# A change to a kernel

A Trainium2 kernel in raw Bass. Each change is traced through the code before it is run; then its result is given, and at the end why.

## The inputs

From the reference program:

~~~python
kernel_name = 'mk_adaln_ffn_d1_seqx_r4_237bf5'
_drawn_inputs = setup_inputs
def setup_inputs(seed: int=0):
    np.random.seed(seed)
    _w = jnp.asarray
    def _rec_inputs():
        import jax
        import jax.numpy as jnp
        _rk = jax.random.key(seed)
        x = -7.109e-05 + 0.9999 * jax.random.normal(jax.random.fold_in(_rk, 1), (128, 64, 1024), jnp.float32)
        _lenS = 64 - jax.random.randint(jax.random.fold_in(_rk, 7), (128,), 0, max(1, 64 // 4) + 1, jnp.int32)
        _lenS2 = 64 - jax.random.randint(jax.random.fold_in(_rk, 8), (128,), 0, max(1, 64 // 4) + 1, jnp.int32)
        itok_B_0_15 = jax.random.randint(jax.random.fold_in(_rk, 11), (128,), 0, 16, jnp.int32)
        return (x, itok_B_0_15)
    x, itok_B_0_15 = _rec_inputs()
    def _L0_cond_setup():
        import jax, jax.numpy as jnp
        import numpy as np
        B, C, T = (64, 64, 1024)
        S, D = (16, 64)
        key = jax.random.key(seed)
        k1, k2, k3 = jax.random.split(key, 3)
        x = jax.random.normal(k1, (B, C, T), dtype=jnp.float32)
        condition = jax.random.randint(k2, (B,), 0, S, dtype=jnp.int64)
        bound = float(np.sqrt(6.0 / C))
        weights = jax.random.uniform(k3, (S, C, D), dtype=jnp.float32, minval=-bound, maxval=bound)
        return {'x': x, 'condition': condition, 'weights': weights}
    _L0_cond_all = _L0_cond_setup()
    _L0_cond_in = {k: v for k, v in _L0_cond_all.items() if k in ('weights',)}
    del _L0_cond_all
    def _L0_ffn_setup():
        import jax, jax.numpy as jnp
        import numpy as np
        B, S, IN, OUT = (4, 512, 1024, 1024)
        key = jax.random.key(seed)
        k_x, k_w, k_s, k_b = jax.random.split(key, 4)
        x = jax.random.normal(k_x, (B, S, IN), dtype=jnp.float16)
        w_q = jax.random.randint(k_w, (IN, OUT), -128, 128, dtype=jnp.int32).astype(jnp.int8)
        scale = (jax.random.uniform(k_s, (OUT,), dtype=jnp.float32) * 0.02 + 0.001).astype(jnp.float16)
        bias = jax.random.normal(k_b, (OUT,), dtype=jnp.float16)
        return {'x': x, 'w_q': w_q, 'scale': scale, 'bias': bias}
    _L0_ffn_all = _L0_ffn_setup()
    _L0_ffn_in = {k: v for k, v in _L0_ffn_all.items() if k in ('w_q', 'scale', 'bias')}
    del _L0_ffn_all
    return {'x': x, 'itok_B_0_15': itok_B_0_15, 'L0_cond_weights': _L0_cond_in['weights'], 'L0_ffn_w_q': _L0_ffn_in['w_q'], 'L0_ffn_scale': _L0_ffn_in['scale'], 'L0_ffn_bias': _L0_ffn_in['bias']}
def setup_inputs(seed=0):
    import zlib
    import numpy as np
    out = dict(_drawn_inputs(seed))
    spreads = {}
    factors = {}
    for name, (base, spread) in spreads.items():
        noise = np.random.default_rng([zlib.crc32(name.encode()), seed]).standard_normal(out[name].shape)
        drawn = base * np.exp(spread * noise) if base else spread * noise
        out[name] = jnp.asarray(drawn.astype(out[name].dtype))
    for name, factor in factors.items():
        out[name] = (out[name] * factor).astype(out[name].dtype)
    return out
~~~

## The kernel

This version passes the check below.

~~~python
import concourse.bass as bass
from concourse import mybir
from contextlib import ExitStack
def cond_ffn_residual(
    nc: bass.Bass,
    x: bass.AP,
    cond: bass.AP,
    cond_w: bass.AP,
    w_q_words: bass.AP,
    scale: bass.AP,
    bias: bass.AP,
    out: bass.AP,
):
    fp32 = mybir.dt.float32
    fp32r = mybir.dt.float32r
    fp16 = mybir.dt.float16
    int8 = mybir.dt.int8
    int32 = mybir.dt.int32
    ALU = mybir.AluOpType
    ACT = mybir.ActivationFunctionType
    P = 128
    Q = 32
    NQ = P // Q
    B, C, T = x.shape
    _, S, D = cond_w.shape
    O = bias.shape[0]
    BP = P // C
    PAIRS = B // BP
    KT = T // P
    TQ = T // NQ
    NH = 512
    HALVES = O // NH
    SLOTS = 4
    ROUNDS = PAIRS // SLOTS
    TWO = 2
    GP = HALVES * BP
    DMA = 16
    WARM = (5, 16)
    S3_LATE = 4
    WQ_BLOCKS = [(0, 2), (2, 4), (4, KT)]
    WQ_BLOCK_OF = [n for n, (lo, hi) in enumerate(WQ_BLOCKS) for _ in range(lo, hi)]
    GROUPS = [0, 2, 1, 3]
    LAST = PAIRS - 1
    END_PIECES = [slice(0, NH), slice(NH, NH + NH // 2), slice(NH + NH // 2, O)]
    EARLY = 5
    KH = KT // 2
    x_pairs = x.rearrange("(n b) c t -> n (b c) t", b=BP)
    out_pairs = out.rearrange("(n b) d o -> n (b d) o", b=BP)
    wq_tiles = w_q_words.rearrange("(g k t) o -> g t k o", g=NQ, t=Q)
    def rows(b):
        return slice(b * C, (b + 1) * C)
    def cols(h):
        return slice(h * NH, (h + 1) * NH)
    def exists(pair):
        return 0 <= pair < PAIRS if isinstance(pair, int) else True
    def at_least(eng, semaphore, value):
        if not isinstance(value, int) or value > 0:
            eng.wait_ge(semaphore, value)
    ctx = ExitStack()
    with ctx:
        def sb(name, shape, dt):
            return ctx.enter_context(nc.sbuf_tensor(name, shape, dt))
        def pb(name, shape, dt):
            return ctx.enter_context(nc.psum_tensor(name, shape, dt))
        def sem(name):
            return ctx.enter_context(nc.semaphore(name))
        cond_sb = sb("cond_sb", [1, B], int32)
        table = sb("table", [P, S, D], fp32)
        parts = sb("parts", [P, S, 3 * D], fp32r)
        wq_words = sb("wq_words", [P, KT, O // 4], int32)
        wq_sb = wq_words[:, :, :].bitcast(int8)
        w16 = sb("w16", [P, KT, O], fp16)
        w = sb("w", [P, KT, O], fp32r)
        scale_rows = sb("scale_rows", [P, O], fp16)
        one_row = sb("one_row", [P, P], fp16)
        bias_bc = sb("bias_bc", [P, O], fp16)
        table_load = sb("table_load", [P, 1], fp32)
        idle = sb("idle", [P, NH], fp16)
        xq = [sb(f"xq{s}", [P, NQ, TQ], fp32) for s in range(SLOTS)]
        xt = [sb(f"xt{s}", [P, KT, P], fp32) for s in range(TWO)]
        xt_hi = [sb(f"xt_hi{s}", [P, KT, P], fp32r) for s in range(TWO)]
        xt_lo = [sb(f"xt_lo{s}", [P, KT, P], fp32r) for s in range(TWO)]
        gg = [[sb(f"gg{s}_{b}", [P, O], fp32r) for b in range(BP)] for s in range(TWO)]
        cw = [[sb(f"cw{s}_{b}", [P, 2 * D], fp32r) for b in range(BP)] for s in range(TWO)]
        low = sb("low", [P, O], fp32)
        both = [sb(f"both{s}", [P, O], fp32) for s in range(TWO)]
        res = [sb(f"res{s}", [P, O], fp32) for s in range(SLOTS)]
        end_w = [sb(f"end_w_{n}", [P, P], fp32r) for n in ("hi", "lo")]
        end_g = [sb(f"end_g_{n}", [P, O], fp32r) for n in ("hi", "lo")]
        g_ps = [[pb(f"g_ps{s}_{h}", [P, NH], fp32) for h in range(HALVES)] for s in range(TWO)]
        o_ps = [pb(f"o_ps{b}", [P, O], fp32) for b in range(BP)]
        end_ps = g_ps[(LAST - 1) % TWO]
        s_cond = sem("cond_loaded")
        s_table = sem("table_loaded")
        s_scale = sem("scale_loaded")
        s_scale_zero = sem("scale_rows_zeroed")
        s_one = sem("one_row_ready")
        s_scale_ps = sem("scale_spread")
        s_bias = sem("bias_loaded")
        s_wq = [sem(f"wq_loaded{n}") for n in range(len(WQ_BLOCKS))]
        s_w16 = sem("w16_ready")
        s_w = sem("w_ready")
        s_idle = sem("idle_zeroed")
        s_thi = sem("table_high_ready")
        s_tlo = sem("table_low_ready")
        s_xq = [sem(f"xq_loaded{s}") for s in range(SLOTS)]
        s_x = [sem(f"x_loaded{s}") for s in range(SLOTS)]
        s_first = [{n: sem(f"pair{p}_first_half_{n}") for n in ("xt", "xt_hi", "xt_lo")} for p in range(TWO)]
        s_xt = sem("xt_ready")
        s_xthi = sem("xt_hi_ready")
        s_xtlo = sem("xt_lo_ready")
        s_g = sem("g_half_done")
        s_ghi = sem("g_hi_ready")
        s_glo = sem("g_lo_ready")
        s_cw = sem("cw_ready")
        s_o = sem("o_batch_done")
        s_low = sem("low_ready")
        s_both = sem("both_ready")
        s_xb = sem("x_plus_bias_ready")
        s_res = sem("result_ready")
        s_end_zero = sem("end_w_zeroed")
        s_end_w = sem("end_w_ready")
        s_end_hi = sem("end_g_hi_ready")
        s_end_lo = sem("end_g_lo_ready")
        s_end_o = sem("end_half_done")
        s_end_res = sem("end_piece_ready")
        s_last_out = sem("last_pair_half_stored")
        s_out = [sem(f"out_stored{s}") for s in range(SLOTS)]
        block = ctx.enter_context(nc.Block())
        def rounds(eng, period, extra):
            def one(r):
                for s in range(SLOTS):
                    period(r * SLOTS + s, s, r)
            one(0)
            with eng.Fori(1, ROUNDS - 1) as r:
                one(r)
            one(ROUNDS - 1)
            for s in range(extra):
                period(PAIRS + s, s, ROUNDS)
        @block.sync
        def _(sp):
            def pair_of(ap, pair):
                return ap[pair, :, :] if isinstance(pair, int) else (
                    ap[bass.ds(pair, 1), :, :].rearrange("a p t -> (a p) t"))
            def load_group(pair, s, g):
                sp.dma_start(xq[s][g * Q:(g + 1) * Q, :, :],
                             pair_of(x_pairs, pair)[:, g * TQ:(g + 1) * TQ].rearrange("(q c) t -> c q t", q=NQ)
                             ).then_inc(s_xq[s], DMA)
            def load_quarters(pair, s):
                for g in GROUPS:
                    load_group(pair, s, g)
            def load_x(pair, s):
                sp.dma_start(res[s][:, :], pair_of(x_pairs, pair)).then_inc(s_x[s], DMA)
            def load_wq(n, g):
                lo, hi = WQ_BLOCKS[n]
                sp.dma_start(wq_words[g * Q:(g + 1) * Q, lo:hi, :], wq_tiles[g, :, lo:hi, :]).then_inc(s_wq[n], DMA)
            sp.dma_start(scale_rows[0:Q, :], scale.rearrange("(a o) -> a o", a=1).to_broadcast([Q, O])
                         ).then_inc(s_scale, DMA)
            for n in range(TWO):
                for g in (2, 3):
                    load_wq(n, g)
                for g in (2, 3):
                    load_group(n, n, g)
            for g in GROUPS:
                load_wq(2, g)
            for b in range(BP):
                sp.dma_start(table[rows(b), :, :], cond_w).then_inc(s_table, DMA)
            sp.dma_start(cond_sb[:, :], cond.rearrange("(a b) -> a b", a=1)).then_inc(s_cond, DMA)
            load_quarters(2, 2)
            load_quarters(3, 3)
            sp.dma_start(bias_bc[:, :], bias.rearrange("(a o) -> a o", a=1).to_broadcast([P, O])
                         ).then_inc(s_bias, DMA)
            load_x(0, 0)
            def period(pair, s, r):
                if exists(pair + SLOTS):
                    sp.wait_ge(s_xt, pair + 1)
                    load_quarters(pair + SLOTS, s)
                if exists(pair + 1):
                    t = (s + 1) % SLOTS
                    at_least(sp, s_out[t], DMA * (r + (s + 1) // SLOTS))
                    load_x(pair + 1, t)
                if isinstance(pair, int) and pair - 2 >= LAST - 1:
                    if pair - 2 == LAST - 1:
                        for h in range(HALVES):
                            sp.wait_ge(s_res, LAST + h)
                            sp.dma_start(out_pairs[LAST - 1, :, cols(h)], res[(LAST - 1) % SLOTS][:, cols(h)]
                                         ).then_inc(s_last_out, DMA)
                    else:
                        for n, c in enumerate(END_PIECES):
                            sp.wait_ge(s_end_res, n + 1)
                            sp.dma_start(out_pairs[LAST, :, c], res[LAST % SLOTS][:, c]).then_inc(s_last_out, DMA)
                elif exists(pair - 2):
                    t = (s - 2) % SLOTS
                    sp.wait_ge(s_res, pair - 1)
                    sp.dma_start(pair_of(out_pairs, pair - 2), res[t][:, :]).then_inc(s_out[t], DMA)
            rounds(sp, period, 2)
            for s in range(SLOTS):
                sp.wait_ge(s_out[s], DMA * (ROUNDS - (s >= (LAST - 1) % SLOTS)))
            sp.wait_ge(s_last_out, DMA * (HALVES + len(END_PIECES)))
        @block.gpsimd
        def _(pool):
            def take_low(pair, two):
                pool.wait_ge(s_xt, pair + 1)
                pool.wait_ge(s_xthi, pair + 1)
                nc.gpsimd.tensor_tensor(xt_lo[two][:, :, :], xt[two][:, :, :], xt_hi[two][:, :, :].bitcast(fp32),
                                        ALU.subtract).then_inc(s_xtlo, 1)
            def add_both(pair, t, two, c):
                pool.wait_ge(s_xb, pair + 1)
                pool.wait_ge(s_both, BP * (pair + 1))
                nc.gpsimd.tensor_tensor(res[t][:, c], res[t][:, c], both[two][:, c], ALU.add).then_inc(s_res, 1)
            def add_bias(s, r):
                pool.wait_ge(s_x[s], DMA * (r + 1))
                nc.gpsimd.tensor_tensor(res[s][:, :], res[s][:, :], bias_bc[:, :], ALU.add).then_inc(s_xb, 1)
            def first_low(pair, ks):
                if ks.start >= KH:
                    pool.wait_ge(s_xthi, pair + 1)
                else:
                    pool.wait_ge(s_first[pair]["xt_hi"], 1)
                if pair == 0 and ks.start < KH:
                    pool.wait_ge(s_first[0]["xt"], 1)
                else:
                    pool.wait_ge(s_xt, pair + 1)
                nc.gpsimd.tensor_tensor(xt_lo[pair][:, ks, :], xt[pair][:, ks, :], xt_hi[pair][:, ks, :].bitcast(fp32),
                                        ALU.subtract).then_inc(s_xtlo if ks.start >= KH else s_first[pair]["xt_lo"], 1)
            for n in range(2):
                nc.gpsimd.memset(end_w[n][:, :].bitcast(fp32), 0.0).then_inc(s_end_zero, 1)
            first_low(0, slice(0, 2))
            first_low(0, slice(2, KH))
            first_low(0, slice(KH, KT))
            first_low(1, slice(0, 2))
            first_low(1, slice(2, KH))
            first_low(1, slice(KH, KT))
            pool.wait_ge(s_g, HALVES)
            take_low(2, 0)
            pool.wait_ge(s_bias, DMA)
            add_bias(0, 0)
            add_bias(1, 0)
            pool.wait_ge(s_g, HALVES * 2)
            take_low(3, 1)
            add_both(0, 0, 0, slice(0, O))
            add_bias(2, 0)
            pool.wait_ge(s_g, HALVES * 3)
            take_low(4, 0)
            add_both(1, 1, 1, slice(0, O))
            add_bias(3, 0)
            def period(pair, s, r):
                if isinstance(pair, int) and pair < SLOTS:
                    return
                if isinstance(pair, int) and pair - 2 >= LAST - 1:
                    if pair - 2 == LAST - 1:
                        for h in range(HALVES):
                            pool.wait_ge(s_xb, LAST)
                            pool.wait_ge(s_both, BP * (LAST - 1) + BP * (h + 1))
                            nc.gpsimd.tensor_tensor(res[(LAST - 1) % SLOTS][:, cols(h)],
                                                    res[(LAST - 1) % SLOTS][:, cols(h)],
                                                    both[(LAST - 1) % TWO][:, cols(h)], ALU.add).then_inc(s_res, 1)
                    return
                if exists(pair - 2):
                    add_both(pair - 2, (s - 2) % SLOTS, s % TWO, slice(0, O))
                if exists(pair + 1):
                    pool.wait_ge(s_g, HALVES * pair)
                    take_low(pair + 1, (s + 1) % TWO)
                if exists(pair):
                    add_bias(s, r)
            rounds(pool, period, 2)
        @block.scalar
        def _(act):
            def take_high(pair, two):
                act.wait_ge(s_xt, pair + 1)
                nc.scalar.activation(xt_hi[two][:, :, :], xt[two][:, :, :], ACT.Copy).then_inc(s_xthi, 1)
            def pick(pair, two):
                for b in range(BP):
                    c = act.value_load(cond_sb[0:1, bass.ds(pair * BP + b, 1)], min_val=0, max_val=S - 1)
                    nc.scalar.activation(cw[two][b][:, :],
                                         parts[:, bass.ds(c, 1), b * D:(b + 2) * D].bitcast(fp32)
                                         .rearrange("p a d -> p (a d)"), ACT.Copy).then_inc(s_cw, 1)
            def g_high(pair, two, h):
                act.wait_ge(s_g, HALVES * pair + h + 1)
                for b in range(BP):
                    nc.scalar.activation(gg[two][b][rows(b), cols(h)], g_ps[two][h][rows(b), :], ACT.Copy
                                         ).then_inc(s_ghi, 1)
            def widen(k):
                act.wait_ge(s_w16, k + 1)
                nc.scalar.activation(w[:, k, :], w16[:, k, :], ACT.Copy).then_inc(s_w, 1)
            def first_high(pair, h):
                ks = slice(h * KH, (h + 1) * KH)
                if pair == 0 and h == 0:
                    act.wait_ge(s_first[0]["xt"], 1)
                else:
                    act.wait_ge(s_xt, pair + 1)
                nc.scalar.activation(xt_hi[pair][:, ks, :], xt[pair][:, ks, :], ACT.Copy
                                     ).then_inc(s_xthi if h else s_first[pair]["xt_hi"], 1)
            def table_high(at):
                nc.scalar.activation(parts[:, :, at:at + D], table[:, :, :], ACT.Copy).then_inc(s_thi, 1)
            def take_down(pair):
                for b in range(BP):
                    act.wait_ge(s_o, BP * pair + b + 1)
                    at_least(act, s_both, BP * (pair - 1) + b + 1)
                    nc.scalar.activation(low[rows(b), :], o_ps[b][rows(1 - b), :], ACT.Copy).then_inc(s_low, 1)
            for n in range(TWO):
                lo, hi = WQ_BLOCKS[n]
                for g in (0, 1):
                    act.dma_start(wq_words[g * Q:(g + 1) * Q, lo:hi, :], wq_tiles[g, :, lo:hi, :]
                                  ).then_inc(s_wq[n], DMA)
                for g in (0, 1):
                    act.dma_start(xq[n][g * Q:(g + 1) * Q, :, :],
                                  x_pairs[n, :, g * TQ:(g + 1) * TQ].rearrange("(q c) t -> c q t", q=NQ)
                                  ).then_inc(s_xq[n], DMA)
            act.wait_ge(s_idle, 1)
            nc.scalar.activation(table_load[:, :], idle[:, 0:1], ACT.Copy)
            widen(0)
            widen(1)
            first_high(0, 0)
            first_high(0, 1)
            widen(2)
            first_high(1, 0)
            widen(3)
            first_high(1, 1)
            for k in range(KH, KT):
                widen(k)
            act.wait_ge(s_table, BP * DMA)
            table_high(0)
            table_high(2 * D)
            act.wait_ge(s_g, HALVES)
            take_high(2, 0)
            for h in range(HALVES):
                g_high(0, 0, h)
            act.wait_ge(s_thi, 2)
            act.wait_ge(s_tlo, 1)
            act.wait_ge(s_cond, DMA)
            pick(0, 0)
            for h in range(HALVES):
                g_high(1, 1, h)
            pick(1, 1)
            take_down(0)
            take_high(3, 1)
            g_high(2, 0, 0)
            pick(2, 0)
            take_down(1)
            g_high(2, 0, 1)
            def end_high(h):
                act.wait_ge(s_g, HALVES * LAST + h + 1)
                nc.scalar.activation(end_g[0][:, cols(h)], g_ps[LAST % TWO][h][:, :], ACT.Copy).then_inc(s_end_hi, 1)
            def end_pick():
                act.wait_ge(s_end_zero, 2)
                for b in range(BP):
                    c = act.value_load(cond_sb[0:1, LAST * BP + b:LAST * BP + b + 1], min_val=0, max_val=S - 1)
                    for n in range(2):
                        nc.scalar.activation(end_w[n][rows(b), rows(b)],
                                             parts[rows(b), bass.ds(c, 1), n * D:(n + 1) * D].bitcast(fp32)
                                             .rearrange("p a d -> p (a d)"), ACT.Copy).then_inc(s_end_w, 1)
            def end_turn():
                for h in range(HALVES):
                    for b in range(BP):
                        act.wait_ge(s_o, BP * (LAST - 1) + b + 1)
                        act.wait_ge(s_both, BP * (LAST - 1))
                        nc.scalar.activation(low[rows(b), cols(h)], o_ps[b][rows(1 - b), cols(h)], ACT.Copy
                                             ).then_inc(s_low, 1)
                end_high(0)
            def period(pair, s, r):
                if isinstance(pair, int) and pair >= LAST:
                    if pair == LAST:
                        g_high(LAST - 1, (LAST - 1) % TWO, 1)
                        end_pick()
                        end_turn()
                    else:
                        end_high(1)
                    return
                if isinstance(pair, int) and pair < 3:
                    return
                if exists(pair - 1) and not (isinstance(pair, int) and pair == 3):
                    g_high(pair - 1, (s - 1) % TWO, 1)
                if exists(pair + 1):
                    act.wait_ge(s_g, HALVES * pair)
                    take_high(pair + 1, (s + 1) % TWO)
                if exists(pair):
                    act.wait_ge(s_o, BP * (pair - 1))
                    g_high(pair, s % TWO, 0)
                    pick(pair, s % TWO)
                if exists(pair - 1):
                    take_down(pair - 1)
            rounds(act, period, 1)
        @block.vector
        def _(dve):
            nc.vector.memset(idle[:, :], 0.0).then_inc(s_idle, 1)
            nc.vector.memset(scale_rows[Q:2 * Q, :], 0.0).then_inc(s_scale_zero, 1)
            nc.vector.memset(scale_rows[2 * Q:P, :], 0.0).then_inc(s_scale_zero, 1)
            nc.vector.memset(one_row[:, :], 0.0).then_inc(s_one, 1)
            dve.wait_ge(s_one, 1)
            nc.vector.memset(one_row[0:1, :], 1.0).then_inc(s_one, 1)
            def transpose(pair, s, r, two):
                dve.wait_ge(s_xq[s], DMA * NQ * (r + 1))
                nc.vector.transpose(xt[two][:, :, :].rearrange("p j (q c) -> p q j c", c=Q),
                                    xq[s][:, :, :].rearrange("p q (j t) -> p q j t", t=Q)).then_inc(s_xt, 1)
            def g_low(pair, two, h):
                for b in range(BP):
                    dve.wait_ge(s_ghi, GP * pair + BP * h + b + 1)
                    nc.vector.tensor_tensor(gg[two][b][rows(1 - b), cols(h)], g_ps[two][h][rows(b), :],
                                            gg[two][b][rows(b), cols(h)].bitcast(fp32), ALU.subtract
                                            ).then_inc(s_glo, 1)
            def first_turn(h):
                dve.wait_ge(s_xq[0], DMA * NQ)
                nc.vector.transpose(
                    xt[0][:, h * KH:(h + 1) * KH, :].rearrange("p j (q c) -> p q j c", c=Q),
                    xq[0][:, :, h * KH * Q:(h + 1) * KH * Q].rearrange("p q (j t) -> p q j t", t=Q)
                ).then_inc(s_xt if h else s_first[0]["xt"], 1)
            def scale_w(k):
                if k == 0:
                    dve.wait_ge(s_scale_ps, HALVES)
                dve.wait_ge(s_wq[WQ_BLOCK_OF[k]], DMA * NQ)
                nc.vector.tensor_tensor(w16[:, k, :], wq_sb[:, k, :], o_ps[1][:, :], ALU.mult).then_inc(s_w16, 1)
            def add_up(pair, two):
                at_least(dve, s_res, pair - 1)
                for b in range(BP):
                    dve.wait_ge(s_o, BP * pair + b + 1)
                    dve.wait_ge(s_low, BP * pair + b + 1)
                    nc.vector.tensor_tensor(both[two][rows(b), :], o_ps[b][rows(b), :], low[rows(b), :], ALU.add
                                            ).then_inc(s_both, 1)
            scale_w(0)
            scale_w(1)
            first_turn(0)
            first_turn(1)
            scale_w(2)
            transpose(1, 1, 0, 1)
            for k in range(3, KT):
                scale_w(k)
            dve.wait_ge(s_xtlo, 1)
            transpose(2, 2, 0, 0)
            dve.wait_ge(s_table, BP * DMA)
            dve.wait_ge(s_thi, 1)
            nc.vector.tensor_tensor(parts[:, :, D:2 * D], table[:, :, :], parts[:, :, 0:D].bitcast(fp32),
                                    ALU.subtract).then_inc(s_tlo, 1)
            dve.wait_ge(s_xtlo, 2)
            transpose(3, 3, 0, 1)
            for pair in range(TWO):
                for h in range(HALVES):
                    g_low(pair, pair, h)
            add_up(0, 0)
            dve.wait_ge(s_xtlo, 3)
            transpose(4, 0, 1, 0)
            g_low(2, 0, 0)
            add_up(1, 1)
            g_low(2, 0, 1)
            def end_low(h):
                dve.wait_ge(s_end_hi, h + 1)
                nc.vector.tensor_tensor(end_g[1][:, cols(h)], g_ps[LAST % TWO][h][:, :],
                                        end_g[0][:, cols(h)].bitcast(fp32), ALU.subtract).then_inc(s_end_lo, 1)
            def end_sum(h, c):
                end = res[LAST % SLOTS]
                dve.wait_ge(s_xb, PAIRS)
                dve.wait_ge(s_end_o, h + 1)
                nc.vector.tensor_tensor(end[:, c], end_ps[h][:, c.start - h * NH:c.stop - h * NH], end[:, c], ALU.add
                                        ).then_inc(s_end_res, 1)
            def end_turn():
                dve.wait_ge(s_res, LAST - 2)
                for h in range(HALVES):
                    for b in range(BP):
                        dve.wait_ge(s_o, BP * (LAST - 1) + b + 1)
                        dve.wait_ge(s_low, BP * (LAST - 1) + BP * h + b + 1)
                        nc.vector.tensor_tensor(both[(LAST - 1) % TWO][rows(b), cols(h)], o_ps[b][rows(b), cols(h)],
                                                low[rows(b), cols(h)], ALU.add).then_inc(s_both, 1)
                end_low(0)
            def period(pair, s, r):
                if isinstance(pair, int) and pair >= LAST:
                    if pair == LAST:
                        g_low(LAST - 1, (LAST - 1) % TWO, 1)
                        end_turn()
                    else:
                        end_low(1)
                        for c in END_PIECES:
                            end_sum(c.start // NH, c)
                    return
                if isinstance(pair, int) and pair < 3:
                    return
                if exists(pair - 1) and not (isinstance(pair, int) and pair == 3):
                    g_low(pair - 1, (s - 1) % TWO, 1)
                if exists(pair + 2):
                    dve.wait_ge(s_xtlo, pair + 1)
                    transpose(pair + 2, (s + 2) % SLOTS, r + (s + 2) // SLOTS, s % TWO)
                if exists(pair):
                    g_low(pair, s % TWO, 0)
                if exists(pair - 1):
                    add_up(pair - 1, (s - 1) % TWO)
            rounds(dve, period, 1)
        @block.tensor
        def _(pe):
            def product(two, h, k):
                for part in (xt_hi, xt_lo):
                    last = nc.tensor.matmul(g_ps[two][h][:, :], part[two][:, k, :], w[:, k, cols(h)],
                                            start=(k == 0 and part is xt_hi),
                                            stop=(k == KT - 1 and part is xt_lo))
                if k == KT - 1:
                    last.then_inc(s_g, 1)
            def stage2(two, h, ks=range(KT)):
                for k in ks:
                    product(two, h, k)
            def keep_warm(count):
                for _ in range(count):
                    nc.tensor.matmul(o_ps[0][:, cols(0)], idle[:, 0:P], idle[:, :], start=True, stop=True)
            def first_part(pair, part, k):
                for h in range(HALVES):
                    nc.tensor.matmul(g_ps[pair][h][:, :], part[pair][:, k, :], w[:, k, cols(h)],
                                     start=(k == 0 and part is xt_hi), stop=False)
            def first_blocks(pair, k):
                pe.wait_ge(s_w, k + 1)
                for h in range(HALVES):
                    product(pair, h, k)
            def spread_scale():
                pe.wait_ge(s_scale, DMA)
                pe.wait_ge(s_scale_zero, 2)
                pe.wait_ge(s_one, 2)
                for h in range(HALVES):
                    nc.tensor.matmul(o_ps[1][:, cols(h)], one_row[:, :], scale_rows[:, cols(h)], start=True, stop=True
                                     ).then_inc(s_scale_ps, 1)
            def opening():
                keep_warm(WARM[0])
                spread_scale()
                keep_warm(WARM[1])
                pe.wait_ge(s_first[0]["xt_hi"], 1)
                for k in range(2):
                    pe.wait_ge(s_w, k + 1)
                    first_part(0, xt_hi, k)
                pe.wait_ge(s_first[0]["xt_lo"], 1)
                for k in range(2):
                    first_part(0, xt_lo, k)
                pe.wait_ge(s_first[0]["xt_lo"], 2)
                first_blocks(0, 2)
                pe.wait_ge(s_first[1]["xt_hi"], 1)
                for k in range(2):
                    first_part(1, xt_hi, k)
                pe.wait_ge(s_first[1]["xt_lo"], 1)
                for k in range(2):
                    first_part(1, xt_lo, k)
                pe.wait_ge(s_first[1]["xt_lo"], 2)
                first_blocks(1, 2)
                first_blocks(0, 3)
                first_blocks(1, 3)
                for pair in range(TWO):
                    pe.wait_ge(s_xthi, pair + 1)
                    pe.wait_ge(s_xtlo, pair + 1)
                    for k in range(KH, KT):
                        first_blocks(pair, k)
            def stage3_half(two, b, h):
                return nc.tensor.matmul(o_ps[b][:, cols(h)], cw[two][b][:, :], gg[two][b][:, cols(h)],
                                        start=True, stop=True)
            def stage3(pair, two):
                pe.wait_ge(s_ghi, GP * (pair + 1))
                pe.wait_ge(s_glo, GP * (pair + 1))
                pe.wait_ge(s_cw, BP * (pair + 1))
                at_least(pe, s_both, BP * pair)
                for b in range(BP):
                    for h in range(HALVES):
                        last = stage3_half(two, b, h)
                    last.then_inc(s_o, 1)
            pe.wait_ge(s_idle, 1)
            def period(pair, s, r):
                if isinstance(pair, int) and pair == 0:
                    opening()
                    return
                if isinstance(pair, int) and pair == 1:
                    return
                if isinstance(pair, int) and pair - 1 == LAST:
                    pe.wait_ge(s_end_w, 2 * BP)
                    for h in range(HALVES):
                        for part, ready in ((0, s_end_hi), (1, s_end_lo)):
                            pe.wait_ge(ready, h + 1)
                            for n in range(2):
                                last = nc.tensor.matmul(end_ps[h][:, :], end_w[n][:, :], end_g[part][:, cols(h)],
                                                        start=(part == 0 and n == 0), stop=(part == 1 and n == 1))
                        last.then_inc(s_end_o, 1)
                    return
                pe.wait_ge(s_xthi, pair + 1)
                pe.wait_ge(s_xtlo, pair + 1)
                if isinstance(pair, int) and pair == 2:
                    pe.wait_ge(s_ghi, BP)
                    pe.wait_ge(s_glo, BP)
                    stage2(0, 0, range(KH))
                    stage3(0, 0)
                    stage2(0, 0, range(KH, KT))
                    stage2(0, 1)
                    stage3(1, 1)
                    return
                if isinstance(pair, int) and pair == 3:
                    stage2(1, 0)
                    stage2(1, 1, range(S3_LATE))
                    stage3(2, 0)
                    stage2(1, 1, range(S3_LATE, KT))
                    return
                if isinstance(pair, int) and pair == LAST:
                    stage2(LAST % TWO, 0, range(EARLY))
                    stage3(LAST - 1, (LAST - 1) % TWO)
                    stage2(LAST % TWO, 0, range(EARLY, KT))
                    stage2(LAST % TWO, 1)
                    return
                stage2(s % TWO, 0)
                stage3(pair - 1, (s - 1) % TWO)
                stage2(s % TWO, 1)
            rounds(pe, period, 1)
_INS = ['x', 'itok_B_0_15', 'L0_cond_weights', 'L0_ffn_w_q', 'L0_ffn_scale', 'L0_ffn_bias']
_OUTS = [((128, 64, 1024), 'float32')]
def kernel(**inputs):
    import numpy as _np
    import concourse.bacc as _bacc
    from concourse import mybir as _mybir
    from concourse.bass_utils import run_bass_kernel_spmd as _run
    nc = _bacc.Bacc("TRN2", target_bir_lowering=False, num_devices=1)
    arrays, args = {}, []
    for name in _INS:
        a = _np.ascontiguousarray(inputs[name])
        if a.dtype == _np.int8:
            a = a.view(_np.int32)
        if name == 'L0_cond_weights':
            a = _np.ascontiguousarray(a.transpose(1, 0, 2))
        arrays[f"in_{name}_dram"] = a
        args.append(nc.dram_tensor(f"in_{name}_dram", a.shape, _mybir.dt.from_np(a.dtype), kind="ExternalInput").ap())
    for i, (shape, dtype) in enumerate(_OUTS):
        dt = _mybir.dt.from_np(_np.dtype(dtype))
        args.append(nc.dram_tensor(f"out_{i}_dram", shape, dt, kind="ExternalOutput").ap())
    cond_ffn_residual(nc, *args)
    r = _run(nc, [arrays], core_ids=[0])
    got = tuple(r.results[0][f"out_{i}_dram"] for i in range(len(_OUTS)))
    return got[0]
~~~

## The check

Each version is built for the chip and then run in the instruction-level simulator with its race detector on. The run must end, and the outputs must be finite and agree with the reference within bounds. A version can fail by a data race, a semaphore race, a deadlock, NaN or inf, wrong values, a read of memory that it has not written, or a refusal by the build. The simulator fills memory that was never written with NaN and refuses most reads of bytes that still belong to an earlier tile.

## Change 1, to the kernel above

~~~diff
--- before.py
+++ after.py
@@ -16,6 +16,7 @@
     fp16 = mybir.dt.float16
     int8 = mybir.dt.int8
     int32 = mybir.dt.int32
+    bf16 = mybir.dt.bfloat16
     ALU = mybir.AluOpType
     ACT = mybir.ActivationFunctionType
     P = 128
@@ -42,7 +43,11 @@
     GROUPS = [0, 2, 1, 3]
     LAST = PAIRS - 1
     END_PIECES = [slice(0, NH), slice(NH, NH + NH // 2), slice(NH + NH // 2, O)]
-    EARLY = 5
+    END_S3 = 4
+    F16 = 2 * 4
+    ONE = 2.0 ** -25
+    SUM_RANGE = (2.0 ** -100, 2.0 ** 102)
+    EXPONENT = 0x7F000000
     KH = KT // 2
     x_pairs = x.rearrange("(n b) c t -> n (b c) t", b=BP)
     out_pairs = out.rearrange("(n b) d o -> n (b d) o", b=BP)
@@ -53,6 +58,10 @@
         return slice(h * NH, (h + 1) * NH)
     def exists(pair):
         return 0 <= pair < PAIRS if isinstance(pair, int) else True
+    def scaled(pair):
+        return exists(pair) and (pair >= F16 if isinstance(pair, int) else True)
+    def later_third(pair):
+        return scaled(pair + 1) and exists(pair + 2)
     def at_least(eng, semaphore, value):
         if not isinstance(value, int) or value > 0:
             eng.wait_ge(semaphore, value)
@@ -83,6 +92,13 @@
         gg = [[sb(f"gg{s}_{b}", [P, O], fp32r) for b in range(BP)] for s in range(TWO)]
         cw = [[sb(f"cw{s}_{b}", [P, 2 * D], fp32r) for b in range(BP)] for s in range(TWO)]
         low = sb("low", [P, O], fp32)
+        lo16 = [sb(f"lo16_{s}", [P, KT, P], fp16) for s in range(TWO)]
+        ones = sb("ones", [P, P], bf16)
+        size = sb("size", [P, O], bf16)
+        sums = [sb(f"sums{s}", [P, 1], bf16) for s in range(SLOTS)]
+        clamped = sb("clamped", [P, 1], fp32)
+        factor = [sb(f"factor{s}", [P, 1], fp32) for s in range(SLOTS)]
+        inverse = [sb(f"inverse{s}", [P, 1], fp32) for s in range(SLOTS)]
         both = [sb(f"both{s}", [P, O], fp32) for s in range(TWO)]
         res = [sb(f"res{s}", [P, O], fp32) for s in range(SLOTS)]
         end_w = [sb(f"end_w_{n}", [P, P], fp32r) for n in ("hi", "lo")]
@@ -117,6 +133,12 @@
         s_low = sem("low_ready")
         s_both = sem("both_ready")
         s_xb = sem("x_plus_bias_ready")
+        s_ones = sem("ones_ready")
+        s_size = sem("size_summed")
+        s_sum = sem("size_spread")
+        s_clamped = sem("size_read")
+        s_factor = sem("factor_ready")
+        s_xs = sem("x_scaled")
         s_res = sem("result_ready")
         s_end_zero = sem("end_w_zeroed")
         s_end_w = sem("end_w_ready")
@@ -131,8 +153,9 @@
             def one(r):
                 for s in range(SLOTS):
                     period(r * SLOTS + s, s, r)
-            one(0)
-            with eng.Fori(1, ROUNDS - 1) as r:
+            for r in range(F16 // SLOTS):
+                one(r)
+            with eng.Fori(F16 // SLOTS, ROUNDS - 1) as r:
                 one(r)
             one(ROUNDS - 1)
             for s in range(extra):
@@ -204,6 +227,11 @@
                 pool.wait_ge(s_xthi, pair + 1)
                 nc.gpsimd.tensor_tensor(xt_lo[two][:, :, :], xt[two][:, :, :], xt_hi[two][:, :, :].bitcast(fp32),
                                         ALU.subtract).then_inc(s_xtlo, 1)
+            def take_low16(pair, two):
+                pool.wait_ge(s_xt, pair + 1)
+                pool.wait_ge(s_xthi, pair + 1)
+                nc.gpsimd.tensor_tensor(lo16[two][:, :, :], xt[two][:, :, :], xt_hi[two][:, :, :].bitcast(fp32),
+                                        ALU.subtract).then_inc(s_xtlo, 1)
             def add_both(pair, t, two, c):
                 pool.wait_ge(s_xb, pair + 1)
                 pool.wait_ge(s_both, BP * (pair + 1))
@@ -232,6 +260,7 @@
             first_low(1, slice(KH, KT))
             pool.wait_ge(s_g, HALVES)
             take_low(2, 0)
+            nc.gpsimd.memset(ones[:, :], ONE).then_inc(s_ones, 1)
             pool.wait_ge(s_bias, DMA)
             add_bias(0, 0)
             add_bias(1, 0)
@@ -255,19 +284,40 @@
                                                     res[(LAST - 1) % SLOTS][:, cols(h)],
                                                     both[(LAST - 1) % TWO][:, cols(h)], ALU.add).then_inc(s_res, 1)
                     return
-                if exists(pair - 2):
+                if later_third(pair):
+                    add_bias(s, r)
+                    pool.wait_ge(s_g, HALVES * pair)
+                    take_low16(pair + 1, (s + 1) % TWO)
                     add_both(pair - 2, (s - 2) % SLOTS, s % TWO, slice(0, O))
+                    return
+                add_both(pair - 2, (s - 2) % SLOTS, s % TWO, slice(0, O))
                 if exists(pair + 1):
                     pool.wait_ge(s_g, HALVES * pair)
-                    take_low(pair + 1, (s + 1) % TWO)
-                if exists(pair):
-                    add_bias(s, r)
+                    if scaled(pair + 1):
+                        take_low16(pair + 1, (s + 1) % TWO)
+                    else:
+                        take_low(pair + 1, (s + 1) % TWO)
+                add_bias(s, r)
             rounds(pool, period, 2)
         @block.scalar
         def _(act):
             def take_high(pair, two):
                 act.wait_ge(s_xt, pair + 1)
                 nc.scalar.activation(xt_hi[two][:, :, :], xt[two][:, :, :], ACT.Copy).then_inc(s_xthi, 1)
+            def pick_scaled(pair, s):
+                act.wait_ge(s_factor, TWO * (pair - F16 + 1))
+                for b in range(BP):
+                    c = act.value_load(cond_sb[0:1, bass.ds(pair * BP + b, 1)], min_val=0, max_val=S - 1)
+                    nc.scalar.activation(cw[s % TWO][b][:, :],
+                                         parts[:, bass.ds(c, 1), b * D:(b + 2) * D].bitcast(fp32)
+                                         .rearrange("p a d -> p (a d)"), ACT.Copy, scale=inverse[s][:, 0:1]
+                                         ).then_inc(s_cw, 1)
+            def sum_size(pair, s, r):
+                at_least(act, s_size, pair - F16)
+                act.wait_ge(s_xq[s], DMA * NQ * (r + 1))
+                with nc.allow_low_precision(reason="only the exponent of the sum is used, with room above it"):
+                    nc.scalar.activation(size[:, :], xq[s][:, :, :].rearrange("p q t -> p (q t)"), ACT.Abs,
+                                         accum_out=sums[s][:, 0:1]).then_inc(s_size, 1)
             def pick(pair, two):
                 for b in range(BP):
                     c = act.value_load(cond_sb[0:1, bass.ds(pair * BP + b, 1)], min_val=0, max_val=S - 1)
@@ -343,24 +393,27 @@
                 nc.scalar.activation(end_g[0][:, cols(h)], g_ps[LAST % TWO][h][:, :], ACT.Copy).then_inc(s_end_hi, 1)
             def end_pick():
                 act.wait_ge(s_end_zero, 2)
+                act.wait_ge(s_factor, TWO * (LAST - F16 + 1))
                 for b in range(BP):
                     c = act.value_load(cond_sb[0:1, LAST * BP + b:LAST * BP + b + 1], min_val=0, max_val=S - 1)
                     for n in range(2):
                         nc.scalar.activation(end_w[n][rows(b), rows(b)],
                                              parts[rows(b), bass.ds(c, 1), n * D:(n + 1) * D].bitcast(fp32)
-                                             .rearrange("p a d -> p (a d)"), ACT.Copy).then_inc(s_end_w, 1)
+                                             .rearrange("p a d -> p (a d)"), ACT.Copy,
+                                             scale=inverse[LAST % SLOTS][rows(b), 0:1]).then_inc(s_end_w, 1)
             def end_turn():
+                end_high(0)
                 for h in range(HALVES):
                     for b in range(BP):
                         act.wait_ge(s_o, BP * (LAST - 1) + b + 1)
                         act.wait_ge(s_both, BP * (LAST - 1))
                         nc.scalar.activation(low[rows(b), cols(h)], o_ps[b][rows(1 - b), cols(h)], ACT.Copy
                                              ).then_inc(s_low, 1)
-                end_high(0)
             def period(pair, s, r):
                 if isinstance(pair, int) and pair >= LAST:
                     if pair == LAST:
                         g_high(LAST - 1, (LAST - 1) % TWO, 1)
+                        take_down(LAST - 2)
                         end_pick()
                         end_turn()
                     else:
@@ -370,15 +423,20 @@
                     return
                 if exists(pair - 1) and not (isinstance(pair, int) and pair == 3):
                     g_high(pair - 1, (s - 1) % TWO, 1)
-                if exists(pair + 1):
-                    act.wait_ge(s_g, HALVES * pair)
-                    take_high(pair + 1, (s + 1) % TWO)
-                if exists(pair):
-                    act.wait_ge(s_o, BP * (pair - 1))
+                act.wait_ge(s_g, HALVES * pair)
+                take_high(pair + 1, (s + 1) % TWO)
+                act.wait_ge(s_o, BP * (pair - 1))
+                if scaled(pair):
+                    take_down(pair - 2)
+                    g_high(pair, s % TWO, 0)
+                    pick_scaled(pair, s)
+                else:
                     g_high(pair, s % TWO, 0)
                     pick(pair, s % TWO)
-                if exists(pair - 1):
-                    take_down(pair - 1)
+                    if not scaled(pair + 1):
+                        take_down(pair - 1)
+                if scaled(pair + 4):
+                    sum_size(pair + 4, s, r + 1)
             rounds(act, period, 1)
         @block.vector
         def _(dve):
@@ -388,8 +446,24 @@
             nc.vector.memset(one_row[:, :], 0.0).then_inc(s_one, 1)
             dve.wait_ge(s_one, 1)
             nc.vector.memset(one_row[0:1, :], 1.0).then_inc(s_one, 1)
+            def find_factor(pair, s, bank):
+                dve.wait_ge(s_sum, pair - F16 + 1)
+                nc.vector.tensor_scalar(clamped[:, 0:1], bank[:, 0:1], SUM_RANGE[0], SUM_RANGE[1], ALU.max, ALU.min
+                                        ).then_inc(s_clamped, 1)
+                dve.wait_ge(s_clamped, pair - F16 + 1)
+                nc.vector.tensor_scalar(inverse[s][:, 0:1].bitcast(int32), clamped[:, 0:1].bitcast(int32),
+                                        EXPONENT, None, ALU.bitwise_and).then_inc(s_factor, 1)
+                nc.vector.tensor_scalar(factor[s][:, 0:1].bitcast(int32), clamped[:, 0:1].bitcast(int32),
+                                        EXPONENT, EXPONENT, ALU.bitwise_and, ALU.bitwise_xor).then_inc(s_factor, 1)
+            def scale_x(pair, s):
+                dve.wait_ge(s_factor, TWO * (pair - F16 + 1))
+                nc.vector.tensor_scalar(xq[s][:, :, :], xq[s][:, :, :], factor[s][:, 0:1], None, ALU.mult
+                                        ).then_inc(s_xs, 1)
             def transpose(pair, s, r, two):
                 dve.wait_ge(s_xq[s], DMA * NQ * (r + 1))
+                if scaled(pair):
+                    scale_x(pair, s)
+                    dve.wait_ge(s_xs, pair - F16 + 1)
                 nc.vector.transpose(xt[two][:, :, :].rearrange("p j (q c) -> p q j c", c=Q),
                                     xq[s][:, :, :].rearrange("p q (j t) -> p q j t", t=Q)).then_inc(s_xt, 1)
             def g_low(pair, two, h):
@@ -452,6 +526,7 @@
                 nc.vector.tensor_tensor(end[:, c], end_ps[h][:, c.start - h * NH:c.stop - h * NH], end[:, c], ALU.add
                                         ).then_inc(s_end_res, 1)
             def end_turn():
+                end_low(0)
                 dve.wait_ge(s_res, LAST - 2)
                 for h in range(HALVES):
                     for b in range(BP):
@@ -459,11 +534,11 @@
                         dve.wait_ge(s_low, BP * (LAST - 1) + BP * h + b + 1)
                         nc.vector.tensor_tensor(both[(LAST - 1) % TWO][rows(b), cols(h)], o_ps[b][rows(b), cols(h)],
                                                 low[rows(b), cols(h)], ALU.add).then_inc(s_both, 1)
-                end_low(0)
             def period(pair, s, r):
                 if isinstance(pair, int) and pair >= LAST:
                     if pair == LAST:
                         g_low(LAST - 1, (LAST - 1) % TWO, 1)
+                        add_up(LAST - 2, LAST % TWO)
                         end_turn()
                     else:
                         end_low(1)
@@ -477,10 +552,15 @@
                 if exists(pair + 2):
                     dve.wait_ge(s_xtlo, pair + 1)
                     transpose(pair + 2, (s + 2) % SLOTS, r + (s + 2) // SLOTS, s % TWO)
-                if exists(pair):
+                if scaled(pair):
+                    add_up(pair - 2, s % TWO)
                     g_low(pair, s % TWO, 0)
-                if exists(pair - 1):
-                    add_up(pair - 1, (s - 1) % TWO)
+                else:
+                    g_low(pair, s % TWO, 0)
+                    if not scaled(pair + 1):
+                        add_up(pair - 1, (s - 1) % TWO)
+                if scaled(pair + 3):
+                    find_factor(pair + 3, (s + 3) % SLOTS, g_ps[(s + 1) % TWO][1])
             rounds(dve, period, 1)
         @block.tensor
         def _(pe):
@@ -494,6 +574,24 @@
             def stage2(two, h, ks=range(KT)):
                 for k in ks:
                     product(two, h, k)
+            def high(two, h, first):
+                for k in range(KT):
+                    last = nc.tensor.matmul(g_ps[two][h][:, :], xt_hi[two][:, k, :], w[:, k, cols(h)],
+                                            start=(first and k == 0), stop=(not first and k == KT - 1))
+                if not first:
+                    last.then_inc(s_g, 1)
+            def low16(two, h, first, ks=range(KT)):
+                for k in ks:
+                    last = nc.tensor.matmul(g_ps[two][h][:, :], lo16[two][:, k, :], w16[:, k, cols(h)],
+                                            start=(first and k == 0), stop=(not first and k == KT - 1))
+                if not first and KT - 1 in ks:
+                    last.then_inc(s_g, 1)
+            def split_done(pair):
+                pe.wait_ge(s_ghi, GP * (pair + 1))
+                pe.wait_ge(s_glo, GP * (pair + 1))
+            def spread_size(pair, s, bank):
+                pe.wait_ge(s_size, pair - F16 + 1)
+                nc.tensor.matmul(bank[:, 0:1], ones[:, :], sums[s][:, 0:1], start=True, stop=True).then_inc(s_sum, 1)
             def keep_warm(count):
                 for _ in range(count):
                     nc.tensor.matmul(o_ps[0][:, cols(0)], idle[:, 0:P], idle[:, :], start=True, stop=True)
@@ -544,8 +642,7 @@
                 return nc.tensor.matmul(o_ps[b][:, cols(h)], cw[two][b][:, :], gg[two][b][:, cols(h)],
                                         start=True, stop=True)
             def stage3(pair, two):
-                pe.wait_ge(s_ghi, GP * (pair + 1))
-                pe.wait_ge(s_glo, GP * (pair + 1))
+                split_done(pair)
                 pe.wait_ge(s_cw, BP * (pair + 1))
                 at_least(pe, s_both, BP * pair)
                 for b in range(BP):
@@ -586,14 +683,33 @@
                     stage3(2, 0)
                     stage2(1, 1, range(S3_LATE, KT))
                     return
-                if isinstance(pair, int) and pair == LAST:
-                    stage2(LAST % TWO, 0, range(EARLY))
-                    stage3(LAST - 1, (LAST - 1) % TWO)
-                    stage2(LAST % TWO, 0, range(EARLY, KT))
-                    stage2(LAST % TWO, 1)
+                if scaled(pair):
+                    two = s % TWO
+                    high(two, 0, True)
+                    low16(two, 0, False)
+                    if exists(pair + 3):
+                        split_done(pair - 1)
+                        spread_size(pair + 3, (s + 3) % SLOTS, g_ps[(s + 1) % TWO][1])
+                    pe.wait_ge(s_clamped, pair - F16 + 3 if exists(pair + 2) else PAIRS - F16)
+                    if isinstance(pair, int) and pair == LAST:
+                        low16(two, 1, True, range(END_S3))
+                        stage3(LAST - 1, (LAST - 1) % TWO)
+                        low16(two, 1, True, range(END_S3, KT))
+                        high(two, 1, False)
+                        return
+                    low16(two, 1, True)
+                    high(two, 1, False)
+                    stage3(pair - 1, (s - 1) % TWO)
                     return
                 stage2(s % TWO, 0)
+                if scaled(pair + 3):
+                    if pair + 3 == F16:
+                        pe.wait_ge(s_ones, 1)
+                    split_done(pair - 1)
+                    spread_size(pair + 3, (s + 3) % SLOTS, g_ps[(s + 1) % TWO][1])
                 stage3(pair - 1, (s - 1) % TWO)
+                if scaled(pair + 2):
+                    pe.wait_ge(s_clamped, pair - F16 + 3)
                 stage2(s % TWO, 1)
             rounds(pe, period, 1)
 _INS = ['x', 'itok_B_0_15', 'L0_cond_weights', 'L0_ffn_w_q', 'L0_ffn_scale', 'L0_ffn_bias']
~~~

### Trace

1. The diff, in order.
   - Constants: bf16, `END_S3=4`, `F16=8`, `ONE`, `SUM_RANGE`, `EXPONENT`. Helpers `scaled` and `later_third`.
   - SBUF: `lo16`, `ones`, `size`, `sums`, `clamped`, `factor`, `inverse`. Six semaphores.
   - `rounds` unrolls r=0,1, loops r=2..14, then unrolls r=15.
   - Pool: `take_low16`, memset of `ones`, new order in `period`.
   - ScalarE: `pick_scaled`, `sum_size`, `take_down` one period later from pair 8, `end_high(0)` earlier.
   - VectorE: `find_factor`, `scale_x`, `add_up` one period later, `end_low(0)` earlier.
   - TensorE: `high`, `low16`, `spread_size` into column 0 of `g_ps[..][1]`, `stage3` moved.

2. Loop coverage. PAIRS=64, ROUNDS=16, LAST=63. Pairs 0-7 are unrolled, 8-59 looped, 60-63 unrolled. Register pairs are always at least 8, so `scaled` returning true for them is right. `later_third` holds for 7..61.

3. Is any `take_down` or `add_up` skipped or doubled? At pair 6, `scaled(7)` is false, so pair 5 is handled. Pair 7 does none. Pair 8 does 6, and so on to 62, which does 60. LAST does 61 explicitly, then `end_turn` does 62. Both engines follow the same list, so s_low and s_both counts stay aligned. Pool: 7 adds 5, 8 adds 6, 62 adds 60, 63 adds 61, and 64 handles 62. `add_bias` runs once per pair.

4. Size sum. `sum_size(8, 0, 2)` runs in ScalarE period 4 and waits `s_xq[0]` >= 192, the third load of slot 0. SP issues it in its period 4 after s_xt >= 5, and `transpose(4)` is in the VectorE prologue. The last call is pair 59, for 63. Is `xq[s]` overwritten by `scale_x` while ScalarE reads it? `scale_x` waits s_factor, behind s_clamped, s_sum and s_size. That chain closes it, and the reload waits s_xt, which follows s_xs.

5. `sums[s]` reuse: `sum_size(p+4)` comes after `act.wait_ge(s_g, HALVES * pair)`. `spread_size(p)` ran in PE period p-3, ahead of those products; the Trainium skill's TensorE page says matmuls complete in program order. `size` reuse waits s_size.

6. PSUM bank for the spread. In PE period p it is the half-1 bank of pair p-1. `split_done(p-1)` waits both s_ghi and s_glo at 4p, so both readers are finished. The next writer is half 1 of pair p+1, behind `s_clamped >= (p+1)-8+3 = p-4`. Factor p+3 is clamp number p+3-8+1 = p-4, equal. First trip: PE 5 spreads 8 into `g_ps[0][1]`, and PE 6 waits 1 before half 1. Last trip: PE 60 spreads 63, and PE 61 waits 56; pairs 62 and 63 use PAIRS-F16=56, all the factors. The spread's start flag clears a bank with no open group, since half 0 uses another bank.

7. Accumulation flags. Half 0: `high` starts at k=0 and `low16` stops and increments s_g. Half 1 is the reverse. At LAST, `low16` is split at 4; the second range has no k=0, so no second start. `stage3` in between uses the o_ps banks. s_g gains two per pair, reaching 128.

8. `clamped`, `inverse` and `factor` reuse. `find_factor(p+3)` closes period p; the next one is preceded by `transpose(p+3)`, whose wait is s_factor for that pair, so both readers of `clamped` have completed. `inverse[s]` of pair p is read by `pick_scaled(p)`; `find_factor(p+4)` runs in VectorE period p+1, after `g_low(p,1)` waited on `g_high(p,1)`. ScalarE issues that after the picks, and the PSUM page calls its queue strict FIFO. Closed.

9. Deadlock, PE period p: half 0 is counted before `split_done(p-1)`. That needs `g_high(p-1,1)` and `g_low(p-1,1)`, first items of their periods. s_size for p+3 comes from ScalarE period p-1, needing SP period p-1, needing `store(p-4)`, which needs `add_up(p-4)` in VectorE period p-2. All are earlier. `find_factor(p+2)` from VectorE p-1 depends on the PE p-1 spread, placed before `stage3`. `stage3(p-1)` waits s_both >= 2(p-1), from `add_up(p-2)` in VectorE period p. That needs `transpose(p+2)` and `take_down(p-2)`, neither waiting on half 1 of p. No cycle.

10. Tail. VectorE 63: `g_low(62,1)`, `add_up(61,1)` gives s_both=124, then `end_low(0)` waits `end_high(0)`. ScalarE reaches that after `take_down(61)` and `end_pick`, needing s_g=127, posted by half 0. PE then runs `stage3(62)` with s_both 124, met before VectorE blocks. `end_ps` is g_ps[0], drained by `split_done(62)`.

11. Pool operands. `lo16[two]` is rewritten after s_g of the previous user, whose low products precede the counted matmul. First write is for pair 8 in Pool period 7, first read PE 8. `w16` is complete through s_w and never rewritten. `ones` is gated by s_ones at pair 5. `xt` reuse is still covered, since `take_low16` posts s_xtlo after s_xthi.

12. Values. The sum is about 0.8*131072*2^-25, near 0.0031, exponent field 118. The mask keeps 118, so `inverse`=2^-9. The xor gives field 254-118=136, `factor`=2^9. Their product is 1. Scaled x reaches a few thousand, its low part around unity or below, well inside fp16. `cw` and `end_w` take the inverse exactly once. The residual is loaded separately into `res`. The bf16 sum only needs its exponent, and factor and inverse come from the same bits, so a rounded sum still cancels.

13. Legality. Bitwise tensor_scalar has int32 views on both sides; the scalar-operands page says raw-bit immediates are raw 32-bit patterns. Abs with accumulation into bf16 sits inside `allow_low_precision`. ACTIVATE takes a [P,1] scale, though builder treatment of Copy with it is not printed. fp16 by fp16 and bf16 by bf16 matmuls are matched pairs. Pool touches no PSUM. SBUF growth is about 6.5 KB on about 177 KB, inside 208 KiB.

14. Weighing: no ordering or counting fault emerges. The riskiest new access is `find_factor`'s read of a recycled g_ps bank, closed by `pe.wait_ge(s_clamped, pair - F16 + 3 ...)`. The residual risk is builder acceptance of the new operand forms. The forecast is a pass.

Verdict before the run: it passes the check (chance of passing: 82 in 100).

### Result

The version passed the check.

## Why change 1 passed

A near version failed with a data race:

~~~text
RaceCondition: Single-core race (core 0)
WRITE(low) without proper synchronization with prior op READ(low) which is DVE instruction #76, but this WRITE is only synchronized with DVE instructions through #73.
Prior Instruction I-1697 : DVE TensorTensor wait:S[low_ready]>=13 out=[dt.float32@both0_set:[[1024, 64], [1, 1024]]] in=[dt.float32@o_ps0_set:[[1024, 64], [1, 1024]], dt.float32@low_set:[[1024, 64], [1, 1024]]] op=AluOpType.add  update:S[both_ready]++1
[cut]
~~~

From that version to this one:

~~~diff
--- before.py
+++ after.py
@@ -428,6 +428,5 @@
                 act.wait_ge(s_o, BP * (pair - 1))
                 if scaled(pair):
-                    if scaled(pair - 1):
-                        take_down(pair - 2)
+                    take_down(pair - 2)
                     g_high(pair, s % TWO, 0)
                     pick_scaled(pair, s)
@@ -435,5 +434,6 @@
                     g_high(pair, s % TWO, 0)
                     pick(pair, s % TWO)
-                    take_down(pair - 1)
+                    if not scaled(pair + 1):
+                        take_down(pair - 1)
                 if scaled(pair + 4):
                     sum_size(pair + 4, s, r + 1)
@@ -554,10 +554,10 @@
                     transpose(pair + 2, (s + 2) % SLOTS, r + (s + 2) // SLOTS, s % TWO)
                 if scaled(pair):
-                    if scaled(pair - 1):
-                        add_up(pair - 2, s % TWO)
+                    add_up(pair - 2, s % TWO)
                     g_low(pair, s % TWO, 0)
                 else:
                     g_low(pair, s % TWO, 0)
-                    add_up(pair - 1, (s - 1) % TWO)
+                    if not scaled(pair + 1):
+                        add_up(pair - 1, (s - 1) % TWO)
                 if scaled(pair + 3):
                     find_factor(pair + 3, (s + 3) % SLOTS, g_ps[(s + 1) % TWO][1])
~~~

The easiest place to break is the hand-over from pair 7 to pair 8, where `take_down` and `add_up` start running one period later. `scaled` compares with `F16` only for an int, and the loop starts at `F16 // SLOTS`, so pair 8 is a register. Pair 7 does neither call because of `if not scaled(pair + 1):`. Pair 8 then does `take_down(pair - 2)` and `add_up(pair - 2, s % TWO)` for pair 6, once each.

In the near version pair 7 already handled pair 6. The guard `if scaled(pair - 1):` was meant to skip pair 8, but a register makes it true while the program is built, so pair 6 ran twice.

The message fits. `low_ready>=13` with `both0` is `add_up(6)`, b=0, because 2*6+0+1=13. The unordered write is likely the repeated `take_down(6)`, b=0. Its own wait is `BP * (pair - 1) + b + 1` = 11, and its `s_o` wait of 13 is met before that read. The latest VectorE work behind it is likely `transpose(9)`, reached through `take_high(9)`. Two `g_low(7, 0)` instructions and then the read follow, matching #73 to #76.

That the write needs a wait covering the read comes from the message. The double call comes from the code.

The trace in hindsight. The forecast was right. Step 3 decided it, with step 2's reading of registers: "Pair 7 does none. Pair 8 does 6" is exactly what the near version lacked. It counted the calls but did not spell out that `low` is a single buffer whose waits assume one call per pair. 

The result settles step 13's open doubt: the build takes `ACT.Copy` with `scale=inverse[s][:, 0:1]`, and the bf16 accumulation as well. It also bears out the values of step 12 and the absence of a deadlock argued in step 9, for these inputs in the simulator. Behaviour on a chip was not run.

To carry over. When a change shifts a per-pair step by one period at the border between unrolled and register-indexed periods, list which pair each border period handles. Evaluate every Python guard separately for an int and for a register.
